# A change to a kernel

A Trainium2 kernel in Tile for eight cores. Each change is traced through the code before it is run; then its result is given, and at the end why.

## The inputs

From the reference program:

~~~python
kernel_name = 'mk_seq_preln_d1_jaxref_r4_acc514'
~~~

The reference program's inputs, by name, type and shape, before any split over the cores:

~~~text
L0_attn_x: bfloat16 [16, 512, 256]
L0_attn_time_decay: bfloat16 [256]
L0_attn_time_first: bfloat16 [256]
L0_attn_time_mix_k: bfloat16 [1, 1, 256]
L0_attn_time_mix_v: bfloat16 [1, 1, 256]
L0_attn_time_mix_r: bfloat16 [1, 1, 256]
L0_attn_Wk: bfloat16 [256, 256]
L0_attn_Wv: bfloat16 [256, 256]
L0_attn_Wr: bfloat16 [256, 256]
L0_attn_Wo: bfloat16 [256, 256]
L0_ffn_dw_kernel: bfloat16 [256, 1, 3]
L0_ffn_dw_bias: bfloat16 [256]
L0_ffn_pw_w: bfloat16 [256, 256]
L0_ffn_pw_b: bfloat16 [256]
L0_ffn_router_w: bfloat16 [8, 256]
L0_ffn_router_b: bfloat16 [8]
L0_ffn_expert_w: bfloat16 [8, 256, 256]
L0_ffn_expert_b: bfloat16 [8, 256]
L0_ffn_out_w: bfloat16 [256, 256]
L0_ffn_out_b: bfloat16 [256]
L0_ffn_norm_w: bfloat16 [256]
L0_ffn_ff_down_w: bfloat16 [64, 256]
L0_ffn_ff_down_b: bfloat16 [64]
L0_ffn_ff_up_w: bfloat16 [256, 64]
L0_ffn_ff_up_b: bfloat16 [256]
~~~

## The kernel

This version passes the check below. Parts that the changes do not touch are left out, as marked.

~~~python
from contextlib import ExitStack
from concourse import mybir
from concourse.libnrt import CoreAddress, get_dma_mask_from_physical, logical_to_physical_core_id
dt = mybir.dt
A = mybir.AluOpType
F = mybir.ActivationFunctionType
ET = mybir.EngineType
BF = dt.bfloat16
FP = dt.float32
# ... lines 10 to 45 stand in the diff
def kernel(tc, ins, outs):
    nc = tc.nc
    V, G, S, T = nc.vector, nc.gpsimd, nc.scalar, nc.tensor
    x = ins["L0_attn_x"][:].flatten_outer_dims()
    NU = 4
    with (
        nc.allow_low_precision(reason="bf16 intermediates"),
        tc.sbuf_pool(name="cst", bufs=1) as C,
        tc.sbuf_pool(name="wrk", bufs=1) as W,
        tc.psum_pool(name="ps", bufs=1) as PB,
        ExitStack() as stack,
# ... lines 57 to 63 stand in the diff
        def row(eng, dst, name):
            a = ins[name]
            a = a[:].unsqueeze(0) if len(a.shape) == 1 else a[:, 0, :]
            eng.dma_start(out=dst, in_=a)
        def nat(eng, name):
            t = C.tile([128, 2, 256], BF, name=f"N_{name}")
            eng.dma_start(out=t[:], in_=ins[name][:].rearrange("(n p) c -> p n c", p=128))
            return t
        def wT(name, rows, cols, src=None):
            s = src if src is not None else ins[name][:]
            t = C.tile([128, cols // 128, rows], BF, name=f"T_{name}")
# ... lines 75 to 78 left out
        row(nc.scalar, rowsA[0:1, :], "L0_attn_time_mix_k")
        row(G, rowsA[1:2, :], "L0_attn_time_mix_v")
        wkN = nat(nc.sync, "L0_attn_Wk")
        row(nc.scalar, rowsA[3:4, :], "L0_attn_time_decay")
        row(G, rowsA[2:3, :], "L0_attn_time_mix_r")
        wrN = nat(nc.sync, "L0_attn_Wr")
        row(nc.scalar, rowsA[4:5, :], "L0_attn_time_first")
        wvN = nat(nc.scalar, "L0_attn_Wv")
        loadx(1)
        loadx(2)
# ... lines 89 to 94 stand in the diff
        nc.sync.dma_start(out=rw8[:], in_=ins["L0_ffn_router_w"][:])
        rbb = C.tile([128, 8], BF, name="rbb")
        nc.sync.dma_start(out=rbb[:], in_=ins["L0_ffn_router_b"][:].unsqueeze(0).to_broadcast([128, 8]))
        exb = C.tile([128, 512], BF, name="exb")
        for q in range(4):
            nc.sync.dma_start(
# ... lines 101 to 108 stand in the diff
        nc.sync.dma_start(out=nwb[:], in_=ins["L0_ffn_norm_w"][:].unsqueeze(0).to_broadcast([128, 256]))
        upN = C.tile([128, 2, 64], BF, name="upN")
        nc.sync.dma_start(out=upN[:], in_=ins["L0_ffn_ff_up_w"][:].rearrange("(n p) c -> p n c", p=128))
        dnb = C.tile([1, 64], BF, name="dnb")
        row(nc.sync, dnb[:], "L0_ffn_ff_down_b")
        pwT = wT("L0_ffn_pw_w", 256, 256)
        woT = wT("L0_attn_Wo", 256, 256)
        exT = wT("L0_ffn_expert_w", 2048, 256, ins["L0_ffn_expert_w"][:].flatten_outer_dims())
        outT = wT("L0_ffn_out_w", 256, 256)
        dnT = wT("L0_ffn_ff_down_w", 64, 256)
        ident = C.tile([128, 128], BF, name="ident")
# ... lines 120 to 127 stand in the diff
        fTs = [C.tile([65, 256], BF, name=f"fT{u}") for u in range(NU)]
        for t in fTs:
            G.memset(t[64:65, :], 1.0)
        vecA = C.tile([128, 2, 5], FP, name="vecA")
        omix = C.tile([128, 2, 3], FP, name="omix")
        ew = C.tile([128, 2], FP, name="ew")
        wneg = C.tile([128, 2], FP, name="wneg")
# ... lines 135 to 148 stand in the diff
        def op(name):
            def reg(fn):
                ops[name] = fn
                return fn
            return reg
        def psum(shape, dtype, i):
            return PB.tile(shape, dtype, name=f"b{i}")
        def scaled(e, out, in_, sc):
            if e is S:
                S.activation(out=out, in_=in_, func=F.Copy, scale=sc)
            else:
                e.tensor_scalar(out=out, in0=in_, scalar1=sc, scalar2=None, op0=A.mult)
        def copy(e, out, in_):
            if e is S:
                S.activation(out=out, in_=in_, func=F.Copy)
            else:
                e.tensor_copy(out, in_)
        @op("pv")
        def _(e, b):
            t = cur["pv"] = psum([128, 2, 8], BF, b)
            for j in range(2):
                T.transpose(t[:, j, 0:5], rowsA[:, j * 128:(j + 1) * 128], ident[0:5, 0:5])
        @op("vA")
        def _(e, b):
            V.tensor_copy(vecA[:], cur["pv"][:, :, 0:5])
        @op("omx")
        def _(e, b):
            V.tensor_scalar(out=omix[:], in0=vecA[:, :, 0:3], scalar1=-1.0, scalar2=1.0, op0=A.mult, op1=A.add)
        @op("ew")
        def _(e, b):
            S.activation(out=ew[:], in_=vecA[:, :, 3], func=F.Exp)
        @op("wn")
        def _(e, b):
            V.tensor_scalar(out=wneg[:], in0=ew[:], scalar1=-1.0, scalar2=None, op0=A.mult)
        @op("cu")
        def _(e, b):
            V.tensor_tensor(out=cu[:], in0=vecA[:, :, 4], in1=ew[:], op=A.subtract)
        def mixops(nm, i, src):
            @op(f"tw{nm}")
            def _(e, b):
                t = cur["tw" + nm] = psum([128, 2, 256], BF, b)
                for j in range(2):
                    for n in range(2):
                        T.transpose(t[:, j, n * 128:(n + 1) * 128], src[:, n, j * 128:(j + 1) * 128], ident[:])
            for j in range(2):
                @op(f"wa{nm}{j}")
                def _(e, b, j=j):
                    scaled(e, mixa[nm][:, j, :], cur["tw" + nm][:, j, :], vecA[:, j, i:i + 1])
                @op(f"wb{nm}{j}")
                def _(e, b, j=j):
                    scaled(e, mixb[nm][:, j, :], cur["tw" + nm][:, j, :], omix[:, j, i:i + 1])
        for i, (nm, src) in enumerate((("k", wkN), ("v", wvN), ("r", wrN))):
# ... lines 201 to 212 stand in the diff
        for tap in range(3):
            for j in range(2):
                @op(f"pw{tap}{j}")
                def _(e, b, tap=tap, j=j):
                    scaled(e, pws[tap][:, j, :], pwT[:, j, :], dwf[:, j, tap:tap + 1])
        @op("pbm")
        def _(e, b):
            t = cur["pbm"] = psum([128, 2], FP, b)
            for j in range(2):
                for jj in range(2):
                    T.matmul(t[:, j:j + 1], lhsT=pwT[:, jj, j * 128:(j + 1) * 128], rhs=vecB[:, jj, 0:1], start=jj == 0, stop=jj == 1)
        @op("pwb")
        def _(e, b):
            V.tensor_tensor(out=pwb[:], in0=cur["pbm"][:], in1=vecB[:, :, 1], op=A.add)
        @op("rtm")
        def _(e, b):
            t = cur["rtm"] = psum([128, 2, 8], BF, b)
            for j in range(2):
                T.transpose(t[:, j, :], rw8[:, j * 128:(j + 1) * 128], ident[0:8, 0:8])
        @op("rT")
        def _(e, b):
            V.tensor_copy(rT[:], cur["rtm"][:])
        @op("dnm")
        def _(e, b):
            t = cur["dnm"] = psum([64, 1], FP, b)
            T.matmul(t[:], lhsT=dnb[:], rhs=onesm[0:1, 0:1], start=True, stop=True)
        @op("dnf")
        def _(e, b):
            V.tensor_copy(dnbf[:], cur["dnm"][:])
        @op("upm")
        def _(e, b):
            t = cur["upm"] = psum([64, 256], BF, b)
            for n in range(2):
                T.transpose(t[:, n * 128:(n + 1) * 128], upN[:, n, :], ident[:])
        @op("upc")
        def _(e, b):
            copy(e, upT[0:64, :], cur["upm"][:])
# ... lines 250 to 256 stand in the diff
            for n in range(2):
                @op(f"bs{k}{u}{n}")
                def _(e, b, n=n):
                    V.bn_stats(s6[:, n, :], src()[:, n, :])
                @op(f"ba{k}{u}{n}")
                def _(e, b, n=n):
                    V.bn_aggr(mv[:, n, :], s6[:, n, :])
                @op(f"xa{k}{u}{n}")
                def _(e, b, n=n):
                    if e is S:
# ... lines 267 to 278 stand in the diff
            return xn
        def trans_ops(u, k, src, pad, prev):
            xT = W.tile([128, 2, pad + 256], BF, name=f"xT{k}{u}")
            for n in range(2):
                @op(f"tr{k}{u}{n}")
                def _(e, b, n=n):
                    if n == 0:
                        cur["tr" + k, u] = psum([128, 2, 256], BF, b)
                    for j in range(2):
                        T.transpose(cur["tr" + k, u][:, j, n * 128:(n + 1) * 128], src[:, n, j * 128:(j + 1) * 128], ident[:])
            @op(f"xe{k}{u}")
            def _(e, b):
                copy(e, xT[:, :, pad:], cur["tr" + k, u][:])
            if pad:
                @op(f"xp{k}{u}")
                def _(e, b):
                    if prev is None:
                        V.memset(xT[:, :, 0:pad], 0.0)
                    else:
                        V.tensor_copy(xT[:, :, 0:pad], prev[:, :, 256:256 + pad])
            return xT
        prev = {}
        for u in range(NU):
            def unit(u):
# ... lines 303 to 305 left out
                xn = norm_ops(u, "A", lambda: xt[u])
                me["xnT"] = xnT = trans_ops(u, "A", xn, 1, p.get("xnT"))
                for nm in "kvr":
                    for j in range(2):
                        @op(f"{nm}m{u}{j}")
                        def _(e, b, nm=nm, j=j):
                            if j == 0:
                                cur[nm, u] = psum([128, 2, 256], FP, b)
# ... lines 314 to 319 left out
                me["Q"] = Q = W.tile([128, 2, 257], FP, name=f"Q{u}")
                X = W.tile([128, 2, 2, 256], BF, name=f"X{u}")
                cm = W.tile([128, 2, 2, 256], BF, name=f"cm{u}")
                vb = W.tile([128, 2, 256], BF, name=f"vb{u}")
                er = W.tile([128, 2, 256], BF, name=f"er{u}")
                me["ab"] = ab = W.tile([128, 2, 2, 258], BF, name=f"ab{u}")
                ev = W.tile([128, 2, 256], BF, name=f"ev{u}")
                bv = W.tile([128, 2, 256], BF, name=f"bv{u}")
                den = W.tile([128, 2, 256], FP, name=f"den{u}")
                num = W.tile([128, 2, 256], BF, name=f"num{u}")
# ... lines 330 to 345 left out
                    def _(e, b, j=j):
                        V.tensor_tensor_scan(out=Q[:, j, 1:], data0=cur["k", u][:, j, :], data1=wneg[:, j:j + 1].to_broadcast([128, 256]), initial=Q[:, j, 0:1], op0=A.max, op1=A.add)
                    @op(f"xu{u}{j}")
                    def _(e, b, j=j):
                        V.tensor_scalar(out=X[:, 1, j, :], in0=X[:, 0, j, :], scalar1=cu[:, j:j + 1], scalar2=None, op0=A.add)
                    @op(f"sb{u}{j}")
                    def _(e, b, j=j):
                        V.tensor_tensor_scan(out=ab[:, 1, j, 1:257], data0=e1[:, j, :], data1=e2[:, j, :], initial=ab[:, 1, j, 0:1], op0=A.mult, op1=A.add)
                    @op(f"sa{u}{j}")
                    def _(e, b, j=j):
                        V.tensor_tensor_scan(out=ab[:, 0, j, 1:257], data0=e1[:, j, :], data1=ev[:, j, :], initial=ab[:, 0, j, 0:1], op0=A.mult, op1=A.add)
                @op(f"xw{u}")
                def _(e, b):
                    V.tensor_tensor(out=X[:, 0], in0=cur["k", u][:], in1=Q[:, :, 0:256], op=A.subtract)
                @op(f"cn{u}")
                def _(e, b):
                    V.tensor_scalar(out=cm[:], in0=X[:], scalar1=0.0, scalar2=None, op0=A.min)
                @op(f"cx{u}")
                def _(e, b):
                    V.tensor_scalar(out=X[:], in0=X[:], scalar1=0.0, scalar2=None, op0=A.max)
                @op(f"vb{u}")
                def _(e, b):
                    copy(e, vb[:], cur["v", u][:])
                @op(f"er{u}")
                def _(e, b):
                    S.activation(out=er[:], in_=cur["r", u][:], func=F.Exp, scale=-1.0)
                @op(f"op{u}")
                def _(e, b):
                    e.tensor_scalar(out=er[:], in0=er[:], scalar1=1e30, scalar2=1.0, op0=A.min, op1=A.add)
                @op(f"en{u}")
                def _(e, b):
                    S.activation(out=cm[:], in_=cm[:], func=F.Exp)
                @op(f"ex{u}")
                def _(e, b):
                    S.activation(out=X[:], in_=X[:], func=F.Exp, scale=-1.0)
                def tt(name, out, a, c, o):
                    @op(name)
                    def _(e, b):
                        e.tensor_tensor(out=out, in0=a, in1=c, op=o)
                tt(f"ev{u}", ev[:], e2, vb[:], A.mult)
                tt(f"bv{u}", bv[:], be, vb[:], A.mult)
                tt(f"da{u}", den[:], al, ab[:, 1, :, 0:256], A.mult)
                tt(f"db{u}", den[:], den[:], be, A.add)
                tt(f"dc{u}", den[:], den[:], er[:], A.mult)
                tt(f"na{u}", num[:], al, ab[:, 0, :, 0:256], A.mult)
                tt(f"nb{u}", num[:], num[:], bv[:], A.add)
                tt(f"rw{u}", num[:], num[:], rec[:], A.mult)
                @op(f"ln{u}")
                def _(e, b):
                    S.activation(out=den[:], in_=den[:], func=F.Ln)
                @op(f"rc{u}")
                def _(e, b):
                    S.activation(out=rec[:], in_=den[:], func=F.Exp, scale=-1.0)
                x1 = W.tile([128, 2, 256], BF, name=f"x1{u}")
                for n in range(2):
                    @op(f"wo{u}{n}")
                    def _(e, b, n=n):
                        if n == 0:
                            cur["wo", u] = psum([128, 2, 256], FP, b)
                        for j in range(2):
                            T.matmul(cur["wo", u][:, n, :], lhsT=num[:, j, n * 128:(n + 1) * 128], rhs=woT[:, j, :], start=j == 0, stop=j == 1)
                @op(f"x1{u}")
                def _(e, b):
                    V.tensor_tensor(out=x1[:], in0=cur["wo", u][:], in1=xt[u][:], op=A.add)
                xn2 = norm_ops(u, "B", lambda: x1)
                me["xn2T"] = xT = trans_ops(u, "B", xn2, 2, p.get("xn2T"))
                sil = W.tile([128, 2, 256], BF, name=f"sil{u}")
                x1T = W.tile([128, 2, 256], BF, name=f"x1T{u}")
                for j in range(2):
                    @op(f"cv{u}{j}")
                    def _(e, b, j=j):
                        if j == 0:
                            cur["cv", u] = psum([128, 2, 256], FP, b)
                        i = 0
                        for tap in range(3):
                            for jj in range(2):
                                T.matmul(cur["cv", u][:, j, :], lhsT=pws[tap][:, jj, j * 128:(j + 1) * 128], rhs=xT[:, jj, tap:tap + 256], start=i == 0, stop=i == 5)
                                i += 1
                    @op(f"sl{u}{j}")
# ... lines 425 to 430 stand in the diff
                    for n in range(2):
                        for j in range(2):
                            T.matmul(t[:, n, :], lhsT=x1T[:, j, n * 128:(n + 1) * 128], rhs=rT[:, j, :], start=j == 0, stop=j == 1)
                lg = W.tile([128, 2, 8], FP, name=f"lg{u}")
                m8 = W.tile([128, 2, 8], FP, name=f"m8{u}")
                i8 = W.tile([128, 2, 8], dt.uint32, name=f"i8{u}")
                dm = W.tile([128, 2], FP, name=f"dm{u}")
                w12 = W.tile([128, 2, 2], FP, name=f"w12{u}")
                idf = W.tile([128, 2, 2], FP, name=f"idf{u}")
                rwt = W.tile([128, 2, 2, 8], FP, name=f"rwt{u}")
                @op(f"lg{u}")
                def _(e, b):
                    V.tensor_tensor(out=lg[:], in0=cur["lm", u][:], in1=rbb[:].unsqueeze(1).to_broadcast([128, 2, 8]), op=A.add)
                for n in range(2):
                    @op(f"mx{u}{n}")
                    def _(e, b, n=n):
                        V.max(m8[:, n, :], lg[:, n, :])
                    @op(f"mi{u}{n}")
                    def _(e, b, n=n):
                        V.max_index(i8[:, n, :], m8[:, n, :], lg[:, n, :])
                tt(f"dm{u}", dm[:], m8[:, :, 0], m8[:, :, 1], A.subtract)
                @op(f"th{u}")
                def _(e, b):
                    S.activation(out=dm[:], in_=dm[:], func=F.Tanh, scale=0.5)
                for i, sg in ((0, 0.5), (1, -0.5)):
                    @op(f"w{i}{u}")
                    def _(e, b, i=i, sg=sg):
                        e.tensor_scalar(out=w12[:, i, :], in0=dm[:], scalar1=sg, scalar2=0.5, op0=A.mult, op1=A.add)
                    @op(f"eq{i}{u}")
                    def _(e, b, i=i):
                        V.tensor_tensor(out=rwt[:, i], in0=iota[:].unsqueeze(1).to_broadcast([128, 2, 8]), in1=idf[:, :, i:i + 1].to_broadcast([128, 2, 8]), op=A.is_equal)
                    @op(f"mu{i}{u}")
                    def _(e, b, i=i):
                        V.tensor_tensor(out=rwt[:, i], in0=rwt[:, i], in1=w12[:, i, :].unsqueeze(2).to_broadcast([128, 2, 8]), op=A.mult)
                @op(f"id{u}")
                def _(e, b):
                    V.tensor_copy(idf[:], i8[:, :, 0:2])
                tt(f"ad{u}", rwt[:, 0], rwt[:, 0], rwt[:, 1], A.add)
                cT = W.tile([128, 2, 256], BF, name=f"cT{u}")
                for n in range(2):
                    def tile_ops(n):
                        tsl = slice(n * 128, (n + 1) * 128)
                        key = (u, n)
                        @op(f"dg{u}{n}")
                        def _(e, b):
                            t = cur["dg", key] = W.tile([128, 8, 128], BF, name=f"dg{b}")
                            G.affine_select(out=t[:], in_=rwt[:, 0, n, :].unsqueeze(2).to_broadcast([128, 8, 128]), pattern=[[0, 8], [-1, 128]], compare_op=A.is_equal, fill=0.0, base=0, channel_multiplier=1)
                        @op(f"bi{u}{n}")
                        def _(e, b):
                            zs = cur["z", key] = [psum([128, 512], FP, i) for i in b]
                            for q in range(4):
                                T.matmul(zs[q][:], lhsT=onesm[32 * q:32 * q + 1, :], rhs=exb[32 * q:32 * q + 1, :], start=True, stop=False, tile_position=(32 * q, 0))
                        for q in range(4):
                            @op(f"z{u}{n}{q}")
                            def _(e, b, q=q):
                                for j in range(2):
                                    T.matmul(cur["z", key][q][:], lhsT=x1T[:, j, tsl], rhs=exT[:, j, q * 512:(q + 1) * 512], start=False, stop=j == 1)
                            @op(f"y{u}{n}{q}")
                            def _(e, b, q=q):
                                if q == 0:
                                    cur["ye", key] = W.tile([128, 4, 512], BF, name=f"ye{b}")
                                S.activation(out=cur["ye", key][:, q, :], in_=cur["z", key][q][:], func=F.Silu)
                        @op(f"cm{u}{n}")
                        def _(e, b):
                            t = cur["cp", key] = psum([128, 2, 128], FP, b)
                            ye, dg = cur["ye", key], cur["dg", key]
# ... lines 497 to 499 left out
                                    T.matmul(t[:, hh, :], lhsT=ye[:, x8 // 2, o:o + 128], rhs=dg[:, x8, :], start=x8 == 0, stop=x8 == 7)
                        @op(f"ct{u}{n}")
                        def _(e, b):
# ... lines 503 to 582 stand in the diff
                S.preload_act_table_set(ACT_SETS[e])
                continue
            slots = [int(c) for c in b.split(",")] if b else [None]
            ops[name](eng.get(e), slots if name.startswith("bi") else slots[0])
~~~

## The check

Each version is built for the chip and then run in the instruction-level simulator with its race detector on. The run must end, and the outputs must be finite and agree with the reference within bounds. A version can fail by a data race, a semaphore race, a deadlock, NaN or inf, wrong values, a read of memory that it has not written, or a refusal by the build. The simulator fills memory that was never written with NaN and refuses most reads of bytes that still belong to an earlier tile. Tile gives a tile its slot at its first write; tiles of one tag take their slots in the order in which the code first writes them, while other ready work may be reordered; a deadlock over slots is found when the kernel is built. The race detector takes semaphore waits and drains, with what follows from them, as order. Queue order serves between TensorE's matmuls and transposes, except in the row-tile case below; on another engine it does not order a compute instruction's write after an earlier compute instruction's read, whatever the distance. It also counts as data races, when nothing orders them, two engines on one PSUM bank and 32-partition quadrant, reads included; two matmuls from different row tiles of one tiling mode into one bank and quadrant; and two Pool instructions in which different Q7 cores both read or both write the same 16 partitions, the cores being counted from each operand's start partition. A wait on an engine's compute instruction covers its earlier compute instructions. Most reads of SBUF or PSUM bytes last written under another tensor's name are refused, padding included.

## Change 1, to the kernel above

~~~diff
--- before.py
+++ after.py
@@ -10,36 +10,38 @@
 NEG = -1.0e38
 ACT_SETS = {"L": "natural_log_exp_and_others", "S": "silu_and_others", "G": "gelu_and_others"}
 ORDER = """
-xpA0:D: xpA2:D: qp0:D: qp2:D: ap0:D: ap2:D: xpB0:D: xpB2:D: bsA00:D: bsA01:D: baA00:D: twk:T:4 baA01:D: veA0:D: rsA0:P: twr:T:5 nbA0:D: pv:T:6 vA:D:
-xaA00:D: wak0:A: bsA10:D: trA00:T:7 wak1:A: twv:T:6 bsA11:D: war0:A: baA10:D: bsA20:D: wav0:A: bsA21:D: wav1:A: baA20:D: bsA30:D: war1:A: baA21:D:
-bsA31:D: set:L: ew:A: veA2:D: baA11:D: baA30:D: rsA2:P: baA31:D: veA1:D: xaA01:D: veA3:D: omx:D: trA01:T: dwf:D: rsA1:P: wbk0:D: nbA2:D: xeA0:A:
-wbk1:D: wn:D: rsA3:P: wbv0:D: pvb:T:4 xaA20:A: km00:T:7 nbA1:D: xpA1:D: wbv1:D: xaA21:A: cu:D: nbA3:D: wbr0:D: wbr1:D: xaA10:A: trA20:T:6 trA21:T:
-qs00:D: km01:T: xaA30:A: vB:D: xeA2:A: trA10:T:5 qs01:D: trA30:T:4 xaA11:A: vm00:T:0 xpA3:D: xaA31:A: xw0:D: km20:T:6 pw00:P: qp1:D: xu00:D: trA11:T:
-xu01:D: trA31:T: xeA1:A: qs20:D: km21:T: pw01:P: xeA3:A: vm20:T:7 cn0:D: qs21:D: en0:A: pw10:P: km10:T:5 cx0:D: km30:T:4 xw2:D: pw11:P: ex0:A: km11:T:
-qp3:D: qs10:D: km31:T: pw20:P: qs11:D: vm01:T: pw21:P: qs30:D: vm21:T: vb0:A: qs31:D: rm00:T:6 vb2:A: bv0:P: xu20:D: xu21:D: xw1:D: rm20:T:7 xw3:D:
-rm10:T:1 rm30:T:5 cn2:D: xu10:D: en2:A: cx2:D: rm01:T: xu11:D: xu30:D: xu31:D: rm21:T: ex2:A: cn1:D: bv2:P: cn3:D: rm11:T: cx1:D: en1:A: cx3:D:
-rm31:T: ev0:D: vm10:T:4 ev2:D: en3:A: sb00:D: cc:P: vm30:T:2 sb01:D: vm11:T: ex1:A: sb20:D: vm31:T: da0:P: ex3:A: sb21:D: sa00:D: db0:P: er0:A: er2:A:
-sa01:D: pbm:T:6 er1:A: da2:P: rtm:T:7 sa20:D: er3:A: sa21:D: vb1:A: dnm:T:5 db2:P: vb3:A: ap1:D: upm:T:4 op0:D: ap3:D: sb10:D: upc:A: dc0:P: sb11:D:
-sb30:D: da1:P: ln0:A: sb31:D: rc0:A: op2:D: da3:P: op1:D: op3:D: ev1:D: ev3:D: sa10:D: db1:P: sa11:D: db3:P: sa30:D: sa31:D: dc2:P: na0:D: na2:D:
-na1:D: dc1:P: ln2:A: na3:D: nb0:D: rc2:A: nb2:D: dc3:P: rw0:D: ln1:A: rw2:D: wo00:T:4 pwb:D: wo01:T: rc1:A: rT:D: dnf:D: bv1:P: wo20:T:6 x10:D:
-wo21:T: ln3:A: x12:D: rc3:A: bv3:P: nb1:D: bsB00:D: rw1:D: nb3:D: wo10:T:7 bsB01:D: wo11:T: rw3:D: x11:D: wo30:T:5 wo31:T: bsB20:D: x13:D: bsB21:D:
-bsB10:D: bsB11:D: bsB30:D: bsB31:D: baB00:D: baB01:D: baB20:D: baB21:D: baB10:D: baB11:D: baB30:D: baB31:D: veB0:D: veB2:D: veB1:D: rsB0:P: veB3:D:
-rsB2:P: nbB0:D: xaB00:D: xaB01:D: rsB1:P: trB00:T:4 nbB2:D: trB01:T: xaB20:D: xeB0:A: xaB21:D: rsB3:P: trB20:T:6 nbB1:D: trB21:T: xaB10:D: cv00:T:7
-xeB2:A: xaB11:D: nbB3:D: xpB1:D: xaB30:D: trB10:T:5 xaB31:D: set:S: sl00:A: trB11:T: trB30:T:4 xpB3:D: trB31:T: cv20:T:6 xeB1:A: cv01:T: xeB3:A:
-cv10:T:5 sl20:A: sl01:A: cv30:T:4 sl10:A: xs0:D: cv21:T: sl30:A: cv11:T: sl21:A: xs2:D: cv31:T: sl11:A: xs1:D: lm0:T:7 sl31:A: lm2:T:6 lg0:D:
-bi00:T:0,1,2,3 lg2:D: mx00:D: mx01:D: mx20:D: xs3:D: lm1:T:5 z000:T: lg1:D: mx21:D: dm0:D: mx10:D: mx11:D: th0:A: lm3:T:4 dm2:D: mi00:D: y000:A:0
-z001:T: dm1:D: lg3:D: mi01:D: mi20:D: mx30:D: mx31:D: th2:A: mi21:D: z002:T: th1:A: mi10:D: y001:A: dm3:D: mi11:D: mi30:D: mi31:D: id0:D: id2:D:
-z003:T: id1:D: th3:A: id3:D: y002:A: eq00:D: eq10:D: eq02:D: eq12:D: eq01:D: eq11:D: y003:A: eq03:D: eq13:D: w00:D: w10:D: w02:D: w12:D: w01:D: w11:D:
-w03:D: bi20:T:0,1,2,3 w13:D: mu00:D: mu10:D: mu02:D: mu12:D: mu01:D: z200:T: mu11:D: mu03:D: mu13:D: ad0:D: ad2:D: ad1:D: dg00:P:0 ad3:D: z201:T:
-y200:A:1 z202:T: y201:A: dg20:P:1 z203:T: y202:A: cm00:T:7 y203:A: dg10:P:2 bi10:T:0,1,2,3 ct00:D: dg30:P:0 z100:T: z101:T: y100:A:2 z102:T: y101:A:
-z103:T: y102:A: cm20:T:6 y103:A: bi30:T:0,1,2,3 ct20:D: dg01:P:1 z300:T: z301:T: y300:A:0 z302:T: y301:A: z303:T: y302:A: cm10:T:5 y303:A:
-bi01:T:0,1,2,3 ct10:D: dg21:P:2 z010:T: z011:T: y010:A:1 z012:T: y011:A: z013:T: y012:A: cm30:T:4 y013:A: bi21:T:0,1,2,3 ct30:D: dg11:P:0 z210:T:
-z211:T: y210:A:2 z212:T: y211:A: z213:T: y212:A: cm01:T:7 y213:A: bi11:T:0,1,2,3 ct01:D: dg31:P:1 z110:T: z111:T: y110:A:0 z112:T: y111:A: z113:T:
-y112:A: cm21:T:6 y113:A: bi31:T:0,1,2,3 ct21:D: z310:T: z311:T: y310:A:1 z312:T: y311:A: z313:T: y312:A: cm11:T:5 y313:A: cm31:T:4 ct11:D: om00:T:7
-ct31:D: om20:T:6 sq00:A: om10:T:5 sq20:A: om30:T:4 sq10:A: om01:T: sq30:A: om21:T: sq01:A: om11:T: rr0:D: sq21:A: rp0:P: om31:T: rr2:D: sq11:A: rp2:P:
-hb00:D: sq31:A: rr1:D: hb01:D: rp1:P: rr3:D: hb20:D: trC00:T:7 trC01:T: rp3:P: hb21:D: xeC0:A: hb10:D: trC20:T:6 xh0:P: trC21:T: hb30:D: fd0:T:7
-xeC2:A: hb11:D: set:G: ge0:A: trC10:T:6 hb31:D: xh2:P: trC30:T:5 trC11:T: trC31:T: fd2:T:4 xh1:P: xeC1:A: fu0:T:7 xeC3:A: ob0:D: fd1:T:6 xh3:P: ge2:A:
-fd3:T:5 ge1:A: fu2:T:7 ge3:A: fu1:T:4 ob2:D: fu3:T:6 sd0:P: ob1:D: sd2:P: ob3:D: sd1:P: sd3:P:
+xpA0:D: xpA2:D: qp0:D: qp2:D: ap0:D: ap2:D: xpB0:D: xpB2:D: bsA00:D: bsA01:D: baA00:D: twk:T:4 baA01:D: rsA0:P: twr:T:5 nbA0:D: pv:T:6 xaA00:D:
+bsA10:D: trA00:T:7 bsA11:D: twv:T:0 baA10:D: xaA01:D: bsA20:D: trA01:T: bsA21:D: xeA0:A: baA20:D: bsA30:D: pvb:T:7 baA21:D: bsA31:D: rsA2:P: baA11:D:
+baA30:D: baA31:D: vA:D: xpA1:D: dwf:D: wak0:A: rtm:T:6 omx:D: rsA1:P: vB:D: nbA2:D: wbk0:D: wak1:A: wbk1:D: rsA3:P: xaA20:A: nbA1:D: wbv0:D: km00:T:7
+wbv1:D: xaA21:A: wbr0:D: nbA3:D: xaA10:A: wbr1:D: trA20:T:4 rT:D: trA21:T: xaA30:A: km01:T: xeA2:A: trA10:T:6 xaA11:A: xpA3:D: trA30:T:4 km20:T:1
+xaA31:A: wav0:A: trA11:T: trA31:T: km21:T: xeA1:A: pw00:P: xeA3:A: km10:T:6 wav1:A: pw01:P: km11:T: war0:A: km30:T:4 war1:A: km31:T: pw10:P: set:L:
+ew:A: vm00:T:5 vm20:T:2 pw11:P: vm01:T: wn:D: cu:D: pw20:P: qs00:D: vm21:T: vb0:A: rm00:T:3 vb2:A: qs01:D: pw21:P: rm20:T:5 qs20:D: rm10:T:0 qs21:D:
+rm30:T:2 xw0:D: rm01:T: rm21:T: qp1:D: xw2:D: er0:A: rm11:T: er2:A: qp3:D: qs10:D: rm31:T: er1:A: qs11:D: vm10:T:7 er3:A: qs30:D: vm30:T:5 vm11:T:
+qs31:D: vm31:T: vb1:A: xu00:D: xu01:D: xu20:D: vb3:A: pbm:T:7 xu21:D: xw1:D: cc:P: dnm:T:5 xw3:D: upm:T:6 upc:A: cn0:D: cn2:D: en0:A: cx0:D: cx2:D:
+xu10:D: en2:A: xu11:D: bv0:P: xu30:D: xu31:D: cn1:D: ex0:A: cn3:D: bv2:P: cx1:D: cx3:D: ex2:A: ev0:D: ev2:D: sb00:D: en1:A: sb01:D: en3:A: bv1:P:
+sb20:D: sb21:D: ex1:A: da0:P: sa00:D: ex3:A: sa01:D: da2:P: sa20:D: sa21:D: db0:P: ap1:D: op0:D: ap3:D: sb10:D: db2:P: sb11:D: dc0:P: sb30:D: sb31:D:
+da1:P: ln0:A: op2:D: op1:D: op3:D: rc0:A: ev1:D: da3:P: ev3:D: sa10:D: sa11:D: db1:P: sa30:D: db3:P: sa31:D: na0:D: na2:D: dc2:P: na1:D: na3:D: nb0:D:
+dc1:P: ln2:A: nb2:D: nb1:D: rc2:A: rw0:D: dc3:P: pwb:D: dnf:D: ln1:A: wo00:T:4 rw2:D: wo01:T: rc1:A: wo20:T:6 bv3:P: x10:D: ln3:A: wo21:T: rw1:D:
+rc3:A: x12:D: wo10:T:7 wo11:T: nb3:D: bsB00:D: rw3:D: x11:D: wo30:T:5 wo31:T: bsB01:D: bsB20:D: x13:D: bsB21:D: bsB10:D: bsB11:D: bsB30:D: bsB31:D:
+baB00:D: baB01:D: baB20:D: baB21:D: rsB0:P: baB10:D: baB11:D: baB30:D: baB31:D: rsB2:P: nbB0:D: xaB00:D: xaB01:D: rsB1:P: trB00:T:4 nbB2:D: trB01:T:
+xaB20:D: xeB0:A: xaB21:D: rsB3:P: trB20:T:6 nbB1:D: trB21:T: xaB10:D: cv00:T:7 xeB2:A: xaB11:D: nbB3:D: xpB1:D: xaB30:D: xaB31:D: xpB3:D: trB10:T:5
+set:S: sl00:A: trB30:T:4 trB11:T: trB31:T: cv20:T:6 xeB1:A: xeB3:A: cv10:T:5 sl20:A: cv30:T:4 sl10:A: cv01:T: sl30:A: cv21:T: sl01:A: xs0:D: cv11:T:
+sl21:A: xb00:D: xs2:D: cv31:T: sl11:A: xb01:D: xb20:D: xs1:D: lm0:T:7 sl31:A: xb21:D: lm2:T:6 lg0:D: xb10:D: lm1:T:5 xs3:D: lg2:D: bi00:T:0,1,2,3
+mx00:D: lg1:D: mx01:D: mx20:D: lm3:T:4 mx21:D: mx10:D: mx11:D: dm0:D: dm2:D: z000:T: dm1:D: th0:A: mi00:D: lg3:D: th2:A: mi01:D: th1:A: mi20:D:
+mx30:D: mx31:D: mi21:D: z001:T: mi10:D: dm3:D: y000:A:0 mi11:D: mi30:D: mi31:D: id0:D: id2:D: id1:D: th3:A: id3:D: eq00:D: eq10:D: z002:T: eq02:D:
+y001:A: eq12:D: eq01:D: eq11:D: eq03:D: eq13:D: w00:D: w10:D: w02:D: w12:D: w01:D: z003:T: w11:D: y002:A: w03:D: w13:D: mu00:D: mu10:D: mu02:D:
+mu12:D: mu01:D: mu11:D: mu03:D: mu13:D: ad0:D: y003:A: ad2:D: ad1:D: dg00:P:0 ad3:D: xb11:D: xb30:D: bi01:T:0,1,2,3 xb31:D: z010:T: dg01:P:1 z011:T:
+y010:A:1 dg20:P:2 z012:T: y011:A: z013:T: y012:A: cm00:T:7 y013:A: bi20:T:0,1,2,3 ct00:D: dg21:P:0 z200:T: z201:T: y200:A:2 z202:T: y201:A: z203:T:
+y202:A: cm01:T:6 y203:A: om00:T:5 ct01:D: dg10:P:1 bi21:T:0,1,2,3 sq00:A: z210:T: rp00:P: z211:T: y210:A:0 hb00:D: z212:T: y211:A: xh00:D: z213:T:
+y212:A: cm20:T:4 y213:A: bi10:T:0,1,2,3 ct20:D: dg11:P:2 z100:T: z101:T: y100:A:1 z102:T: y101:A: z103:T: y102:A: cm21:T:7 y103:A: bi11:T:0,1,2,3
+ct21:D: dg30:P:0 z110:T: z111:T: y110:A:2 z112:T: y111:A: z113:T: y112:A: cm10:T:6 y113:A: bi30:T:0,1,2,3 ct10:D: dg31:P:1 z300:T: z301:T: y300:A:0
+z302:T: y301:A: z303:T: y302:A: cm11:T:5 y303:A: bi31:T:0,1,2,3 ct11:D: z310:T: z311:T: y310:A:1 z312:T: y311:A: z313:T: y312:A: cm30:T:4 y313:A:
+cm31:T:7 ct30:D: om01:T:6 ct31:D: om20:T:5 sq01:A: om21:T:4 sq20:A: rp01:P: om10:T:7 sq21:A: rp20:P: hb01:D: sq10:A: rp21:P: hb20:D: om11:T:6 rp10:P:
+xh01:D: om30:T:5 hb21:D: sq11:A: hb10:D: sq30:A: om31:T:4 rp11:P: xh20:D: trC00:T:7 rp30:P: xh21:D: sq31:A: hb11:D: xeC00:A: rp31:P: hb30:D: trC01:T:6
+trC20:T:7 xeC01:A: xh10:D: trC21:T:5 hb31:D: xeC20:A: trC10:T:6 xeC21:A: xh11:D: trC11:T:7 xeC10:A: trC30:T:4 xh30:D: trC31:T:5 xh31:D: xeC11:A:
+fd00:T:6 xeC30:A: fd01:T:7 xeC31:A: fd20:T:4 set:G: ge00:A: fd21:T:5 ge01:A: fd10:T:6 ge20:A: fd11:T:7 ge21:A: fd30:T:4 ge10:A: fd31:T:5 ge11:A:
+fu00:T:6 ge30:A: fu01:T:7 ge31:A: ob00:D: fu20:T:4 ob01:D: fu21:T:5 sd00:P: fu10:T:6 ob20:D: fu11:T:7 sd01:P: ob21:D: fu30:T:4 ob10:D: fu31:T:5
+sd20:P: ob11:D: sd21:P: ob30:D: ob31:D: sd10:P: sd11:P: sd30:P: sd31:P:
 """.split()
 def input_shard_spec():
     return {"L0_attn_x": (("core_a", "core_b", "hbm"), None, None)}
@@ -57,7 +59,7 @@
         tc.manual_schedule(engines={ET.Activation, ET.DVE, ET.PE, ET.Pool}),
     ):
         rowsA = C.tile([5, 256], BF, name="rowsA")
-        rowsB = C.tile([2, 256], BF, name="rowsB")
+        rowsB = C.tile([3, 256], BF, name="rowsB")
         xt = [C.tile([128, 2, 256], BF, name=f"xt{u}") for u in range(NU)]
         def loadx(u):
             nc.sync.dma_start(out=xt[u][:], in_=x[u * 256:(u + 1) * 256].rearrange("(n p) c -> p n c", p=128))
@@ -89,6 +91,7 @@
         loadx(3)
         row(nc.sync, rowsB[0:1, :], "L0_ffn_dw_bias")
         row(nc.sync, rowsB[1:2, :], "L0_ffn_pw_b")
+        row(nc.sync, rowsB[2:3, :], "L0_ffn_out_b")
         dwk = C.tile([128, 2, 3], BF, name="dwk")
         nc.sync.dma_start(out=dwk[:], in_=ins["L0_ffn_dw_kernel"][:, 0, :].rearrange("(j p) k -> p j k", p=128))
         rw8 = C.tile([8, 256], BF, name="rw8")
@@ -101,8 +104,6 @@
                 out=exb[32 * q:32 * q + 1, :],
                 in_=ins["L0_ffn_expert_b"][2 * q:2 * q + 2, :].rearrange("e o -> (e o)").unsqueeze(0),
             )
-        outb = C.tile([1, 256], BF, name="outb")
-        row(nc.sync, outb[:], "L0_ffn_out_b")
         upT = C.tile([65, 256], BF, name="upT")
         row(nc.sync, upT[64:65, :], "L0_ffn_ff_up_b")
         nwb = C.tile([128, 256], BF, name="nwb")
@@ -120,8 +121,6 @@
         onesm = C.tile([128, 128], BF, name="onesm")
         G.memset(onesm[:], 1.0)
         G.affine_select(out=ident[:], in_=onesm[:], pattern=[[-1, 128]], compare_op=A.is_equal, fill=0.0, base=0, channel_multiplier=1)
-        mhalf = C.tile([128, 8], FP, name="mhalf")
-        G.memset(mhalf[:], -0.5)
         iota = C.tile([128, 8], FP, name="iota")
         for e in range(8):
             G.memset(iota[:, e:e + 1], float(e))
@@ -135,14 +134,15 @@
         cu = C.tile([128, 2], FP, name="cu")
         mixa = {nm: C.tile([128, 2, 256], BF, name=f"mixa{nm}") for nm in "kvr"}
         mixb = {nm: C.tile([128, 2, 256], BF, name=f"mixb{nm}") for nm in "kvr"}
-        vecB = C.tile([128, 2, 2], BF, name="vecB")
+        vecB = C.tile([128, 2, 3], BF, name="vecB")
+        outc = C.tile([128, 2], FP, name="outc")
         dwf = C.tile([128, 2, 3], FP, name="dwf")
         pws = [C.tile([128, 2, 256], BF, name=f"pws{t}") for t in range(3)]
         pwb = C.tile([128, 2], FP, name="pwb")
         rT = C.tile([128, 2, 8], BF, name="rT")
         dnbf = C.tile([64, 1], FP, name="dnbf")
-        every = [C.tile([128, 8, 2, 256], BF, name=f"every{u}") for u in range(NU)]
-        ov = outs[0][:].rearrange("(r b) (h n p) c -> b h p r n c", b=2, h=2, p=128)
+        every = [[C.tile([128, 8, 256], BF, name=f"every{u}{n}") for n in range(2)] for u in range(NU)]
+        ov = outs[0][:].rearrange("(r b) (h n p) c -> b h n p r c", b=2, h=2, p=128)
         ops = {}
         bank = {}
         cur = {}
@@ -201,12 +201,13 @@
             mixops(nm, i, src)
         @op("pvb")
         def _(e, b):
-            t = cur["pvb"] = psum([128, 2, 2], BF, b)
+            t = cur["pvb"] = psum([128, 2, 4], BF, b)
             for j in range(2):
-                T.transpose(t[:, j, :], rowsB[:, j * 128:(j + 1) * 128], ident[0:2, 0:2])
+                T.transpose(t[:, j, 0:3], rowsB[:, j * 128:(j + 1) * 128], ident[0:3, 0:3])
         @op("vB")
         def _(e, b):
-            V.tensor_copy(vecB[:], cur["pvb"][:])
+            V.tensor_copy(vecB[:], cur["pvb"][:, :, 0:3])
+            V.tensor_copy(outc[:], cur["pvb"][:, :, 2])
         @op("dwf")
         def _(e, b):
             V.tensor_copy(dwf[:], dwk[:])
@@ -250,7 +251,6 @@
         def norm_ops(u, k, src):
             s6 = W.tile([128, 2, 6], FP, name=f"s6{k}{u}")
             mv = W.tile([128, 2, 2], FP, name=f"mv{k}{u}")
-            ve = W.tile([128, 2], FP, name=f"ve{k}{u}")
             rs = W.tile([128, 2], FP, name=f"rs{k}{u}")
             nb = W.tile([128, 2], FP, name=f"nb{k}{u}")
             xn = W.tile([128, 2, 256], BF, name=f"xn{k}{u}")
@@ -267,12 +267,9 @@
                         S.activation(out=xn[:, n, :], in_=src()[:, n, :], func=F.Identity, scale=rs[:, n:n + 1], bias=nb[:, n:n + 1])
                     else:
                         e.tensor_scalar(out=xn[:, n, :], in0=src()[:, n, :], scalar1=mv[:, n, 0:1], scalar2=rs[:, n:n + 1], op0=A.subtract, op1=A.mult)
-            @op(f"ve{k}{u}")
-            def _(e, b):
-                V.tensor_scalar(out=ve[:], in0=mv[:, :, 1], scalar1=1e-5, scalar2=None, op0=A.add)
             @op(f"rs{k}{u}")
             def _(e, b):
-                G.tensor_tensor(out=rs[:], in0=ve[:], in1=mhalf[:, 0:2], op=A.pow)
+                G.tensor_scalar(out=rs[:], in0=mv[:, :, 1], scalar1=1e-5, scalar2=-0.5, op0=A.add, op1=A.pow)
             @op(f"nb{k}{u}")
             def _(e, b):
                 V.scalar_tensor_tensor(out=nb[:], in0=mv[:, :, 0], scalar=-1.0, in1=rs[:], op0=A.mult, op1=A.mult)
@@ -425,6 +422,11 @@
                     def _(e, b, j=j):
                         S.activation(out=sil[:, j, :], in_=cur["cv", u][:, j, :], func=F.Silu, bias=pwb[:, j:j + 1])
                 tt(f"xs{u}", x1T[:], xT[:, :, 2:258], sil[:], A.add)
+                x1b = W.tile([128, 2, 256], BF, name=f"x1b{u}")
+                for j in range(2):
+                    @op(f"xb{u}{j}")
+                    def _(e, b, j=j):
+                        e.tensor_scalar(out=x1b[:, j, :], in0=x1T[:, j, :], scalar1=outc[:, j:j + 1], scalar2=None, op0=A.add)
                 @op(f"lm{u}")
                 def _(e, b):
                     t = cur["lm", u] = psum([128, 2, 8], FP, b)
@@ -503,80 +505,82 @@
                             copy(e, cT[:, :, tsl], cur["cp", key][:])
                         @op(f"om{u}{n}")
                         def _(e, b):
-                            if n == 0:
-                                cur["sp", u] = psum([128, 2, 256], FP, b)
-                            sp = cur["sp", u]
-                            T.matmul(sp[:, n, :], lhsT=onesm[0:1, :], rhs=outb[:], start=True, stop=False)
+                            sp = cur["sp", key] = psum([128, 256], FP, b)
                             for j in range(2):
-                                T.matmul(sp[:, n, j * 128:(j + 1) * 128], lhsT=x1T[:, j, tsl], rhs=ident[:], start=False, stop=False)
+                                T.matmul(sp[:, j * 128:(j + 1) * 128], lhsT=x1b[:, j, tsl], rhs=ident[:], start=j == 0, stop=False)
                             for j in range(2):
-                                T.matmul(sp[:, n, :], lhsT=cT[:, j, tsl], rhs=outT[:, j, :], start=False, stop=j == 1)
+                                T.matmul(sp[:], lhsT=cT[:, j, tsl], rhs=outT[:, j, :], start=False, stop=j == 1)
+                        hb = W.tile([128, 256], BF, name=f"hb{u}{n}")
+                        xh = W.tile([128, 256], BF, name=f"xh{u}{n}")
+                        hT = W.tile([128, 2, 128], BF, name=f"hT{u}{n}")
+                        ss = W.tile([128, 1], FP, name=f"ss{u}{n}")
+                        rr = W.tile([128, 1], FP, name=f"rr{u}{n}")
+                        ob = C.tile([128, 256], BF, name=f"ob{u}{n}")
                         @op(f"sq{u}{n}")
                         def _(e, b):
-                            S.activation(out=hb[:, n, :], in_=cur["sp", u][:, n, :], func=F.Square, accum_out=ss[:, n:n + 1])
+                            S.activation(out=hb[:], in_=cur["sp", key][:], func=F.Square, scale=0.0625, accum_out=ss[:])
+                        @op(f"rp{u}{n}")
+                        def _(e, b):
+                            G.tensor_scalar(out=rr[:], in0=ss[:], scalar1=1e-6, scalar2=-0.5, op0=A.add, op1=A.pow)
                         @op(f"hb{u}{n}")
                         def _(e, b):
-                            V.scalar_tensor_tensor(out=hb[:, n, :], in0=cur["sp", u][:, n, :], scalar=rr[:, n:n + 1], in1=nwb[:], op0=A.mult, op1=A.mult)
+                            V.scalar_tensor_tensor(out=hb[:], in0=cur["sp", key][:], scalar=rr[:], in1=nwb[:], op0=A.mult, op1=A.mult)
+                        tt(f"xh{u}{n}", xh[:], hb[:], x1[:, n, :], A.add)
+                        @op(f"trC{u}{n}")
+                        def _(e, b):
+                            t = cur["trC", key] = psum([128, 2, 128], BF, b)
+                            for j in range(2):
+                                T.transpose(t[:, j, :], hb[:, j * 128:(j + 1) * 128], ident[:])
+                        @op(f"xeC{u}{n}")
+                        def _(e, b):
+                            copy(e, hT[:], cur["trC", key][:])
+                        @op(f"fd{u}{n}")
+                        def _(e, b):
+                            t = cur["fd", key] = psum([64, 128], FP, b)
+                            for j in range(2):
+                                T.matmul(t[:], lhsT=dnT[:, j, :], rhs=hT[:, j, :], start=j == 0, stop=j == 1)
+                        @op(f"ge{u}{n}")
+                        def _(e, b):
+                            S.activation(out=fTs[u][0:64, tsl], in_=cur["fd", key][:], func=F.Gelu, bias=dnbf[:])
+                        @op(f"fu{u}{n}")
+                        def _(e, b):
+                            t = cur["fu", key] = psum([128, 256], FP, b)
+                            T.matmul(t[:], lhsT=fTs[u][:, tsl], rhs=upT[:], start=True, stop=True)
+                        @op(f"ob{u}{n}")
+                        def _(e, b):
+                            V.tensor_tensor(out=ob[:], in0=cur["fu", key][:], in1=xh[:], op=A.add)
+                        @op(f"sd{u}{n}")
+                        def _(e, b):
+                            cc = cur["cc"]
+                            sem = cc.sems[2 * u + n]
+                            ev = every[u][n]
+                            for arm in tc.SwitchCoreId([ET.Pool, ET.SP]):
+                                r = arm.logical % 8
+                                root = arm.logical - r
+                                rp = logical_to_physical_core_id(root, arm.node_id_4)
+                                ca = CoreAddress.from_physical(rp)
+                                if r:
+                                    cc.remote_dma(ev[:, r], ob[:], remote_sem=sem, pid=ca.pnc, routing_id=ca.rid,
+                                                  dma_engine_mask=get_dma_mask_from_physical(arm.pa.phys, rp))
+                                else:
+                                    if f"{u}{n}" == FIRST:
+                                        cc.wait_entry_barrier(synchronizes=[])
+                                    o = ov[u // 2, u % 2, n]
+                                    nc.sync.dma_start(out=o[:, 0], in_=ob[:])
+                                    m = sum(
+                                        bin(get_dma_mask_from_physical(logical_to_physical_core_id(root + q, arm.node_id_4), rp)).count("1")
+                                        for q in range(1, 8)
+                                    )
+                                    cc.wait_inc(sem, m, acquire=[ev[:]])
+                                    nc.sync.dma_start(out=o[:, 1:8], in_=ev[:, 1:8])
                     tile_ops(n)
-                hb = W.tile([128, 2, 256], BF, name=f"hb{u}")
-                xh = W.tile([128, 2, 256], BF, name=f"xh{u}")
-                ss = W.tile([128, 2], FP, name=f"ss{u}")
-                rr = W.tile([128, 2], FP, name=f"rr{u}")
-                ob = C.tile([128, 2, 256], BF, name=f"ob{u}")
-                @op(f"rr{u}")
-                def _(e, b):
-                    e.tensor_scalar(out=rr[:], in0=ss[:], scalar1=1.0 / 256, scalar2=1e-6, op0=A.mult, op1=A.add)
-                @op(f"rp{u}")
-                def _(e, b):
-                    G.tensor_tensor(out=rr[:], in0=rr[:], in1=mhalf[:, 0:2], op=A.pow)
-                tt(f"xh{u}", xh[:], hb[:], x1[:], A.add)
-                hT = trans_ops(u, "C", hb, 0, None)
-                @op(f"fd{u}")
-                def _(e, b):
-                    t = cur["fd", u] = psum([64, 256], FP, b)
-                    for j in range(2):
-                        T.matmul(t[:], lhsT=dnT[:, j, :], rhs=hT[:, j, :], start=j == 0, stop=j == 1)
-                @op(f"ge{u}")
-                def _(e, b):
-                    S.activation(out=fTs[u][0:64, :], in_=cur["fd", u][:], func=F.Gelu, bias=dnbf[:])
-                @op(f"fu{u}")
-                def _(e, b):
-                    t = cur["fu", u] = psum([128, 2, 256], FP, b)
-                    for n in range(2):
-                        T.matmul(t[:, n, :], lhsT=fTs[u][:, n * 128:(n + 1) * 128], rhs=upT[:], start=True, stop=True)
-                @op(f"ob{u}")
-                def _(e, b):
-                    V.tensor_tensor(out=ob[:], in0=cur["fu", u][:], in1=xh[:], op=A.add)
-                @op(f"sd{u}")
-                def _(e, b):
-                    cc = cur["cc"]
-                    for arm in tc.SwitchCoreId([ET.Pool, ET.SP]):
-                        r = arm.logical % 8
-                        root = arm.logical - r
-                        rp = logical_to_physical_core_id(root, arm.node_id_4)
-                        ca = CoreAddress.from_physical(rp)
-                        if r:
-                            cc.remote_dma(every[u][:, r], ob[:], remote_sem=cc.sems[u], pid=ca.pnc, routing_id=ca.rid,
-                                          dma_engine_mask=get_dma_mask_from_physical(arm.pa.phys, rp))
-                        else:
-                            if u == FIRST:
-                                cc.wait_entry_barrier(synchronizes=[])
-                            o = ov[u // 2, u % 2]
-                            nc.sync.dma_start(out=o[:, 0], in_=ob[:])
-                            n = sum(
-                                bin(get_dma_mask_from_physical(logical_to_physical_core_id(root + q, arm.node_id_4), rp)).count("1")
-                                for q in range(1, 8)
-                            )
-                            cc.wait_inc(cc.sems[u], n, acquire=[every[u][:]])
-                            for q in range(1, 8):
-                                nc.sync.dma_start(out=o[:, q], in_=every[u][:, q])
                 return me
             prev = unit(u)
         @op("cc")
         def _(e, b):
-            cur["cc"] = stack.enter_context(tc.collective(replica_groups=[list(range(8))], shared_outs=[t[:] for t in every], sems=NU))
+            cur["cc"] = stack.enter_context(tc.collective(replica_groups=[list(range(8))], shared_outs=[t[:] for ev in every for t in ev], sems=2 * NU))
         eng = {"D": V, "A": S, "P": G, "T": T}
-        FIRST = next(int(x.split(":")[0][2:]) for x in ORDER if x.startswith("sd"))
+        FIRST = next(x.split(":")[0][2:] for x in ORDER if x.startswith("sd"))
         for item in ORDER:
             name, e, b = item.split(":")
             if name == "set":
~~~

### Trace

1. Hunks in order.
 - ORDER is rewritten: banks, ring slots 0-2, and half-unit tails `om/sq/rp/hb/xh/trC/xeC/fd/ge/fu/ob/sd{u}{n}`; `xb` is new, `ve` and `rr` are gone.
 - `rowsB` grows to 3 rows, its third filled by DMA with out_b; `outb` and `mhalf` are removed.
 - `vecB` becomes [128,2,3]; `outc` [128,2] FP is new; `every` becomes 4x2 tiles; `ov` is re-split.
 - `pvb` is padded to 4 columns; `vB` also writes `outc`.
 - `rs` becomes one Pool `tensor_scalar` (add, pow).
 - `x1b` and `xb` are added.
 - `om` takes one bank per half; all later tiles are per half; `sd` uses semaphore `2*u+n` and one 7-row store.
 - The collective gets 8 shared outputs and `sems=2 * NU`.

2. ORDER, opening part. Does any bank get a new tile before its old readers?
 - Bank 7: trA00/trA01, read by `xeA0:A`; then `pvb`, read by `vB:D`; then `km00`, read by qs00, qs01 and xw0; then `vm10`, read by `vb1:A`; then `pbm`.
 - Bank 6: `pv`, `vA:D`, `rtm`, `rT:D`, `trA10`, `xeA1:A`, `km10`, then xw1 before `upm`.
 - Bank 4: twk's four readers end at `wbk1`; trA20, xeA2, trA30, xeA3, km30 follow.
 - Bank 0: `twv` is read last by `wav1:A`, ahead of `rm10`.
 - Bank 5: `war1`, then vm00 with vb0, rm20 with er2, vm30 with vb3, dnm.
 - Bank 2: vm20, vb2, rm30, er3. Banks 1 and 3 serve km20 and rm00, read by xw2 and er0.
 Each reader is listed before the next writer, so neither a slot cycle nor a lost reader appears here.

3. ORDER, the recurrence. `bv0:P` now stands after `en0:A` but before `ex0:A`; bv1 likewise precedes ex1. Does `be` come from `X`? The defining lines of `al, be, e1, e2` are left out. The scan multiplies its state by `e1` and its input by `e2`; with Q the running maximum, new input is weighted by exp(min(x,0)), which is `cm`. That puts `be` beside `e2` in `cm`, written by en0 before bv0. The printed algebra supports the order; the left-out line alone is decisive. The rest holds: ap1 follows sa01, op0 precedes dc0, bv3 precedes nb3, qp3 follows qs21, xpA3 follows xeA2.

4. Activation tables. `ew` and all `er` follow `set:L`; earlier ACT work is only Copy and Identity. `sl00` follows `set:S`; every Square is before `set:G`. The Trainium skill, on ScalarE: Activation LUTs, places cheap functions such as copy and identity in every set, so the later `set:L` spoils none of them.

5. Middle banks and rings. pwb precedes `wo10:T:7`, dnf precedes `wo30:T:5`, upc precedes `wo20:T:6`. `dg`/`ye` slots: 00 takes 0, 01 takes 1, 20 takes 2. Slot 0 next goes to `dg21` and `y210`, both after `cm00`; slot 1 to dg10 after `cm01`; slot 2 to dg11 after `cm20`; finally dg30 takes 0 after cm21 and dg31 takes 1 after cm10. Banks 0-3: `bi01` follows y003, `bi20` follows y013, and `bi31` follows y303. Each release precedes the next first write.

6. Tail banks. om00 sits on 5 and is read by sq00 and hb00, both before `cm11:T:5`. om01 on 6 is read before om11; om20 on 5 before om30; om21 on 4 before om31. Then trC00 takes 7 after hb10, trC01 takes 6 after hb11, trC21 takes 5 after hb30, trC30 takes 4 after hb31. fd10 on 6 follows ge00; fu20 on 4 follows ge30; fu10 on 6 follows ob00; fu31 on 5 follows ob21. No chain turns back on itself.

7. `pvb`. `T.transpose(t[:, j, 0:3], ...)` writes three bf16 elements. Does the odd count harm a neighbour? The Trainium skill, on PSUM, says pairs fill words and the half-word after an odd end is zeroed. Here that is column 3, with j=1 starting 8 bytes on; `cur["pvb"][:, :, 0:3]` never reads it. `rowsB[2:3]` is filled by its DMA under its own name before the transpose. `outc[p,j]` thus holds out_b[128j+p], matching x1T's channel layout. Element alignment for the single-column read at byte 4 is met.

8. `om`. Does `start=j == 0` lose the j=1 half? With j=0, columns 0:128 start and clear the whole bank's bits over all four quadrants. j=1 writes 128:256 with start False: bits clear, so it overwrites. Both cT matmuls then add over 0:256. The PSUM page's first idiom covers this exactly. `x1b` for each unit is complete: xb00/xb01 precede om00, and xb30/xb31 come before om30. The bias enters once.

9. Norms. `scale=0.0625` gives sum(x^2/256), the mean; `rp` adds 1e-6 and raises to -0.5. All Pool operands (`mv`, `ss`, `rr`, `rs`) are SBUF. rsA1 follows baA11, rsB1 follows baB11, and every hb follows its rp. `sq` first fills hb with squares and hb then rewrites it; Tile tracks that WAW. The Trainium skill does not say whether Pool takes pow as a second scalar operation; pow itself already ran on Pool.

10. Half tails. `ge` writes `fTs[u][0:64, tsl]`; row 64 was memset to 1; fu reads the same 128 columns. fd is [64,128], fu [128,256] fp32, 1 KiB, in one bank. hT, xh and ob are all written before their reads; ob is a distinct tile per half.

11. `sd`. Could two halves meet on one semaphore? u=0 n=0 uses 0, u=1 n=1 uses 3, u=3 n=1 uses 7: eight distinct, matching `sems=2 * NU`. `FIRST` is the string "00", compared with f"{u}{n}", so the barrier runs once, on the first sd. `wait_inc` stands before the read of `ev[:, 1:8]`, whose seven rows are exactly those sent. `ov[...]` is p r c; o[:, 1:8] is [128,7,256], the same shape as its source.

12. Space. Only net growth is `x1b`, 4 x 1024 bytes, less `outb` 512 and small tiles: about 3.3 KiB. Recounting the printed tiles, with rec taken as bf16, gives about 40416 x 4 = 161664 plus about 47150 of constants, near 208800 of about 212800. Unprinted tiles prevent a firm total; the printed sum fits.

13. Weighing. No certain fault was found. The riskiest new access is root's read of `ev[:, 1:8]`, closed by `cc.wait_inc(sem, m, acquire=[ev[:]])`. Residual risk is the build: SBUF room and the Pool pow form. The forecast is a pass.

Verdict before the run: it passes the check (chance of passing: 77 in 100).

### Result

The version was refused by the build.

~~~text
AssertionError: tensor_scalar on nc.gpsimd: op0=add and op1=pow must each be one of bypass, add, subtract, mult, max, min, is_equal, is_gt, is_ge, is_le, is_lt, the Pool engine's TENSOR_SCALAR op set (neuron-cc: NCC_IXCG966 "Instruction engine check failed (Pool)"; a bit-vector op pair is a Vector-engine-only form there, NCC_IBIR766). not_equal and the bit-vector ops run on nc.vector.tensor_scalar; divide, pow, mod and abs_max on neither engine's tensor_scalar
~~~

## Trying a fix

The message refuses a `tensor_scalar` on `nc.gpsimd` with `op0=add` and `op1=pow`: add is in Pool's listed set, pow is not, and it adds that neither engine's `tensor_scalar` takes pow. Change 1 brought this in twice: in `rs{k}{u}` with 1e-5 and in `rp{u}{n}` with 1e-6. Step 9 left the form open and relied on pow having run on Pool, but that was `G.tensor_tensor` with the tile `mhalf`, which the change removed. A repair can supply an add in `tensor_scalar` form and a pow in `tensor_tensor` form against a written tile of -0.5. Both stay on Pool inside the same ops, so ORDER and the removal of `ve` and `rr{u}` stand. Both places are mended; no other printed `tensor_scalar` uses pow.

~~~diff
--- before.py
+++ after.py
@@ -122,4 +122,6 @@
         G.memset(onesm[:], 1.0)
         G.affine_select(out=ident[:], in_=onesm[:], pattern=[[-1, 128]], compare_op=A.is_equal, fill=0.0, base=0, channel_multiplier=1)
+        mhalf = C.tile([128, 8], FP, name="mhalf")
+        G.memset(mhalf[:], -0.5)
         iota = C.tile([128, 8], FP, name="iota")
         for e in range(8):
@@ -270,5 +272,6 @@
             @op(f"rs{k}{u}")
             def _(e, b):
-                G.tensor_scalar(out=rs[:], in0=mv[:, :, 1], scalar1=1e-5, scalar2=-0.5, op0=A.add, op1=A.pow)
+                G.tensor_scalar(out=rs[:], in0=mv[:, :, 1], scalar1=1e-5, scalar2=None, op0=A.add)
+                G.tensor_tensor(out=rs[:], in0=rs[:], in1=mhalf[:, 0:2], op=A.pow)
             @op(f"nb{k}{u}")
             def _(e, b):
@@ -522,5 +525,6 @@
                         @op(f"rp{u}{n}")
                         def _(e, b):
-                            G.tensor_scalar(out=rr[:], in0=ss[:], scalar1=1e-6, scalar2=-0.5, op0=A.add, op1=A.pow)
+                            G.tensor_scalar(out=rr[:], in0=ss[:], scalar1=1e-6, scalar2=None, op0=A.add)
+                            G.tensor_tensor(out=rr[:], in0=rr[:], in1=mhalf[:, 0:1], op=A.pow)
                         @op(f"hb{u}{n}")
                         def _(e, b):
~~~

Pool's set lists add, and the passing version already ran `tensor_tensor` pow on Pool, in place for `rr`. The new read of `rs` or `rr` after a Pool write is tracked by Tile, as between `db` and `dc`, and both operands start at the same partition. `mhalf` takes 32 bytes per partition against the trace's estimated room of about 4 KiB. A second fault hidden by the early refusal, such as SBUF space or the eight collective semaphores, remains the main risk. Chance of passing: 82 in 100.

The patched version passed the check.

The run confirms that the split form builds and that the whole change passes, space and eight semaphores included; the patched version was not run on a chip. The patch cures the fault for the check. It gives up the single Pool instruction per `rs` and `rp` and the removal of `mhalf`, but keeps the epsilon add off Vector. Both hunks with pow were tested together, and no other printed place needs mending.

## Why change 1 failed

The deciding rule is the build's: an operation is admitted per engine and per instruction form, so a Pool `tensor_scalar` needs both of its operations in its own set. Before the change the lines were safe because epsilon was added by a separate `tensor_scalar`, in `ve` and `rr{u}`, and the power came from `G.tensor_tensor(..., in1=mhalf[:, 0:2], op=A.pow)`, a different form.

On a chip. The build refuses this version, so no program exists and nothing reaches a chip.

The trace in hindsight. Step 9 went wrong: it reached the faulty form, asked whether Pool takes pow as a second scalar operation, and let "pow itself already ran on Pool" stand in for an answer. The code before the change ran pow only through `G.tensor_tensor` with a memset tile as exponent; a form that needs a tile for a constant is a hint that the scalar form was unavailable. The printed code alone only hints at this; the tool's operation set decides it. Step 13 named the Pool pow form as residual risk but did not rank it above the pass.

Step 12 calls `x1b` the "Only net growth"; `every` keeps its bytes, yet `outc` (8 bytes) is new and `vecB` grows by 4 bytes. Its "about 3.3 KiB" is slightly low too: 4096 + 8 + 4 bytes, less 512 for `outb`, 32 for `mhalf` and 64 for the eight `ve` tiles, is 3500 bytes before padding, about 3.4 KiB. The SBUF fear is closed: the patched version has the same tiles plus the 32-byte `mhalf`, and builds.

To carry over. When a change moves an operation into a `tensor_scalar`, fused or alone, check each of `op0` and `op1` against the set that the engine in question takes for that instruction; an operation that builds as `tensor_tensor` on the same engine, as pow does here, proves nothing for `tensor_scalar`.
